# A change to a kernel

A Trainium2 kernel in raw Bass. Each change is traced through the code before it is run; then its result is given, and at the end why.

## The inputs

The reference program's inputs, by name, type and shape:

~~~text
x: float32 [16, 100, 256]
ctx_768: float32 [16, 361, 192]
mask_BxS_bk0: bool [16, 100]
g_xattn: float32 [2]
g_ffn: float32 [2]
L0_xattn_Wq: float32 [256, 256]
L0_xattn_Wkv: float32 [512, 192]
L0_ffn_gate_w: float32 [256, 8]
L0_ffn_w1: float32 [8, 256, 1024]
L0_ffn_b1: float32 [8, 1024]
L0_ffn_w2: float32 [8, 1024, 256]
L0_ffn_b2: float32 [8, 256]
L1_xattn_w_q: float32 [256, 256]
L1_xattn_b_q: float32 [256]
L1_xattn_w_k: float32 [192, 256]
L1_xattn_b_k: float32 [256]
L1_xattn_w_v: float32 [192, 256]
L1_xattn_b_v: float32 [256]
L1_xattn_w_o: float32 [256, 256]
L1_xattn_b_o: float32 [256]
L1_ffn_w1: float32 [256, 1024]
L1_ffn_b1: float32 [1024]
L1_ffn_w2: float32 [1024, 256]
L1_ffn_b2: float32 [256]
~~~

## The kernel

This version passes the check below. Parts that the changes do not touch are left out, as marked.

~~~python
from contextlib import ExitStack
import concourse.bass as bass
from concourse import mybir
F32 = mybir.dt.float32
BF16 = mybir.dt.bfloat16
U8 = mybir.dt.uint8
U32 = mybir.dt.uint32
ALU = mybir.AluOpType
ACT = mybir.ActivationFunctionType
AX = mybir.AxisListType
B, S, C = 16, 100, 256
SC, CC = 361, 192
NH, D = 16, 16
G = C // 128
# ... lines 15 to 17 left out
KEYS = (128, 128, 105)
KSTEP = 128
HI, LO = 128, CC - 128
Q_PART = (1, 2, 3, 1, 2, 1)
K_PART = (1, 1, 1, 2, 2, 3)
SLOTS = len(Q_PART)
SROWS = SLOTS * D
MROWS = SROWS + 3
SW = S + SC
RING, AHEAD, P_BUFS = 3, 2, 2
CHUNK = 4
CHUNKS = NH // CHUNK
VW, VS, VPAD = 32, 17, 15
PAD = 32
E, F, TOP = 8, 1024, 2
FT = F // 128
W2A = 1
FIX = 256.0
ROUND = 1.5 * 2.0 ** 23 / FIX
SEG = 0.25
SEG_ROUND = 1.5 * 2.0 ** 23 * SEG
QUAD = 4
class Shared:
    pass
def setup_phase(nc, t, sh):
    with ExitStack() as ctx:
        def sb(name, shape, dt=F32):
            return ctx.enter_context(nc.sbuf_tensor(name, shape, dt))
        def sem(name):
            return ctx.enter_context(nc.semaphore(name))
# ... lines 48 to 57 left out
        loaded = sem("small_loaded")
# ... lines 59 to 63 left out
        with nc.Block() as block:
            @block.sync
            def _(sp):
# ... lines 67 to 72 stand in the diff
                sp.dma_start(eb1_rows[:], t["e_b1"].rearrange("e (f p) -> (e f) p", p=128)).then_inc(loaded, 16)
                sp.dma_start(fb1_rows[:], t["f_b1"].rearrange("(f p) -> f p", p=128)).then_inc(loaded, 16)
            @block.gpsimd
# ... lines 76 to 81 stand in the diff
                                       pattern=[[-1, 128]], channel_multiplier=1).then_inc(ident_made, 1)
            @block.scalar
            def _(act):
                for part in range(2):
                    half = slice(part * B // 2, (part + 1) * B // 2)
                    act.dma_start(sh.x[:, half, :], t["x"][half, :, :].rearrange("b s c -> s b c"))\
                        .then_inc(x_loaded[part], 16)
# ... lines 89 to 98 stand in the diff
            def _(pe):
# ... lines 100 to 105 left out
                for n in range(2 * G):
                    pe.transpose(ps[0:HI, 1, n * 128:(n + 1) * 128], wkv_rows[:, n, 0:HI], sh.ident[:])\
                        .then_inc(turned, 1)
                    pe.transpose(ps[0:LO, 2, n * 128:(n + 1) * 128], wkv_rows[:, n, HI:CC], sh.ident[:])\
# ... lines 110 to 112 left out
                pe.transpose(ps[:, 3, 64:64 + E * FT], eb1_rows[:], sh.ident[0:E * FT, 0:E * FT]).then_inc(turned, 1)
                pe.transpose(ps[:, 3, 192:192 + FT], fb1_rows[:], sh.ident[0:FT, 0:FT]).then_inc(turned, 1)
# ... lines 115 to 122 stand in the diff
                    if b % (B // 2) == 0:
                        dve.wait_ge(x_loaded[b // (B // 2)], 16)
                    dve.bn_stats(stats[:, b, :], sh.x[:, b, :]).then_inc(stats_done, 1)
                dve.wait_ge(loaded, 5 * 16)
# ... lines 127 to 134 left out
def rstd_steps(nc, sh, ctx, name):
    rstd_steps_done = ctx.enter_context(nc.semaphore(f"{name}_rstd_steps"))
    rooted = ctx.enter_context(nc.semaphore(f"{name}_rooted"))
    def on_vector(dve):
        dve.tensor_scalar(sh.rstd[:], sh.mv[:, :, 1], EPS, None, ALU.add).then_inc(rstd_steps_done, 1)
# ... lines 140 to 142 left out
    def on_scalar(act):
# ... lines 144 to 152 stand in the diff
        def psum(name, shape):
# ... lines 154 to 160 stand in the diff
        qf = sb("qf", [128, G, S])
        qrest = sb("qrest", [128, G, S])
        krest = sb("krest", [128, G, SC])
        parts = [sb(f"parts{p}", [128, SLOTS, G, SW], BF16) for p in range(2)]
        stack = [sb(f"stack{r}", [MROWS, NH * SW + PAD], BF16) for r in range(RING)]
        v = [sb(f"v{p}", [128, 3, NH * VS + VPAD]) for p in range(2)]
# ... lines 167 to 176 left out
        if not first_layer:
            oT = sb("oT", [128, G, S])
            biased = sb("biased", [S, C])
        scaled = sb("scaled", [S, B])
        rows_ps = psum("rows_ps", [128, 2, 512])
# ... lines 182 to 188 stand in the diff
        xn_made = sem("xn_made")
        xnT_ps = sem("xnT_ps")
# ... lines 191 to 204 left out
        stacked = [[sem(f"stacked{r}_{half}") for half in range(2)] for r in range(RING)]
        m_in = [sem(f"max_rows_in{r}") for r in range(RING)]
# ... lines 207 to 219 left out
        if not first_layer:
# ... lines 221 to 223 left out
            out_read = sem("out_read")
        rstd_vector, rstd_scalar = rstd_steps(nc, sh, ctx, f"att{layer}")
        EXP = 3 * CHUNKS
        FILL = 16 * HG // 2
        ORDER = [g * HG + hh for hh in range(HG) for g in range(G)]
        def of_head(r, h, first, width):
            return slice(h * SW + first, h * SW + first + width)
        def by_head(r):
            return stack[r][:, 0:NH * SW].rearrange("p (h w) -> p h w", w=SW)
        def stages(b):
            return 0 <= b + AHEAD < B, 0 <= b < B, 0 <= b - 1 < B, 0 <= b - 2 < B
        STEPS = range(-AHEAD, B + 2)
# ... lines 236 to 247 stand in the diff
                        sp.wait_ge(st_made, EXP * (n - RING) + (half + 1) * EXP // 2)
# ... lines 249 to 263 stand in the diff
                        sp.wait_ge(q_cut, 4 * (n + 1))
                        sp.wait_ge(repeated, 3 * (n + 1))
                        sp.wait_ge(k2_made, n + 1)
# ... lines 267 to 276 stand in the diff
                        .then_inc(k3_made, 1)
            @block.scalar
            def _(act):
                rstd_scalar(act)
                def read_v(n, kt):
                    rows = KEYS[kt]
# ... lines 283 to 292 left out
                def read_ctxT(n):
                    act.wait_ge(cT_ps, 2 * n + 1)
                    act.activation(ctxT[n % 2][0:LO, 1, :], a_ps[0:LO, 0, 0:SC], ACT.Copy).then_inc(cT_made, 1)
                    act.wait_ge(cT_ps, 2 * n + 2)
                    act.activation(ctxT[n % 2][:, 0, :], a_ps[:, 1, 0:SC], ACT.Copy).then_inc(cT_made, 1)
                def first_k(n):
                    act.wait_ge(k_ps, 2 * (n + 1))
                    if n >= 2:
                        for half in range(2):
                            act.wait_ge(stacked[(n - 2) % RING][half], FILL * ((n - 2) // RING + 1))
                    act.activation(parts[n % 2][:, 0, :, S:SW], a_ps[:, :, 0:SC], ACT.Copy).then_inc(k1_made, 1)
                def second_k(n):
                    act.wait_ge(krest_made, n + 1)
                    act.activation(parts[n % 2][:, 3:5, :, S:SW], krest[:].unsqueeze(1).to_broadcast([128, 2, G, SC]),
# ... lines 307 to 312 left out
                def max_rows(n):
                    r = n % RING
                    act.wait_ge(mT_ps, n + 1)
                    if n >= 1:
                        act.wait_ge(m_in[(n - 1) % RING], 16 * ((n - 1) // RING + 1))
                    act.activation(mT[:], a_ps[0:3 * NH, 1, :].bitcast(BF16)[:, 0:S], ACT.Copy).then_inc(mT_made, 1)
                    act.wait_ge(mT_made, n + 1)
                    if n >= RING:
                        act.wait_ge(st_made, EXP * (n - RING + 1))
                    act.dma_start(by_head(r)[SROWS:MROWS, :, 0:S], mT[:]).then_inc(m_in[r], 16)
                def exponentials(n, c):
                    if CHUNKS * n + c >= P_BUFS:
                        act.wait_ge(pv_done, CHUNKS * n + c - P_BUFS + 1)
                    for kt, rows in enumerate(KEYS):
# ... lines 327 to 329 left out
                def read_oT(n):
# ... lines 331 to 337 stand in the diff
                    if finish:
# ... lines 339 to 363 left out
            def _(pe):
# ... lines 365 to 423 left out
                def turn_sums(n):
# ... lines 425 to 428 left out
                    for c in range(CHUNKS):
                        last = pe.transpose(a_ps[0:S, 0, c * 128:(c + 1) * 128], oT4[:, c * S:(c + 1) * S],
                                            sh.ident[:])
                    last.then_inc(o_turned, 1)
                def turn_o(n):
# ... lines 434 to 438 left out
                    for g in range(G):
                        last = pe.transpose(a_ps[:, 1, g * S:(g + 1) * S], o[:, g * 128:(g + 1) * 128],
                                            sh.ident[0:S, 0:S])
                    last.then_inc(oT_ps, 1)
                def project_out(n):
                    pe.wait_ge(oT_made, n + 1)
                    for c in range(G):
                        last = pe.matmul(a_ps[0:S, 1, 0:C], oT[:, c, :], sh.wo1[:, c, :],
                                         start=(c == 0), stop=(c == G - 1))
                    last.then_inc(out_ps, 1)
                def row_scores(n, i):
                    r = n % RING
                    pairs = NH // 2
                    if i % (pairs // 2) == 0:
                        pe.wait_ge(stacked[r][i // (pairs // 2)], FILL * (n // RING + 1))
                    if pairs * n + i >= 1:
                        pe.wait_ge(rows_read, pairs * n + i)
                    for j in range(2):
                        h = ORDER[2 * i + j]
                        last = pe.matmul(rows_ps[:, j, 0:SC], stack[r][0:SROWS, of_head(r, h, 0, 128)],
                                         stack[r][0:SROWS, of_head(r, h, S, SC)], start=True, stop=True)
                    last.then_inc(rows_made, 1)
                def scores_T(n, c):
# ... lines 462 to 467 stand in the diff
                        elif EXP * n + 3 * c - 3 + kt >= 0:
                            pe.wait_ge(exp_done, EXP * n + 3 * c - 3 + kt + 1)
                        for j in range(CHUNK):
                            h = ORDER[c * CHUNK + j]
                            last = pe.matmul(st_ps[:, kt, j * S:(j + 1) * S],
                                             stack[r][:, of_head(r, h, S + kt * KSTEP, 128)],
                                             stack[r][:, of_head(r, h, 0, S)], start=True, stop=True)
                        last.then_inc(st_made, 1)
                def weighted_sums(n, c):
# ... lines 477 to 481 left out
                    for kt, rows in enumerate(KEYS):
                        pe.wait_ge(exp_done, EXP * n + 3 * c + kt + 1)
                        for j in range(CHUNK):
                            at = ORDER[c * CHUNK + j] * VS
                            last = pe.matmul(o_ps[j * VW:(j + 1) * VW, c * S:(c + 1) * S],
                                             v[n % 2][0:rows, kt, at:at + VW],
# ... lines 488 to 495 stand in the diff
                    if rows:
# ... lines 497 to 543 left out
                    if finish and not first_layer:
# ... lines 545 to 550 stand in the diff
                else:
                    dve.tensor_copy(scaled[:], sh.rstd[:]).then_inc(scaled_ready, 1)
                dve.wait_ge(scaled_ready, 1)
                def normalise(n):
                    if n >= 1:
                        dve.wait_ge(xnT_ps, n)
# ... lines 557 to 568 stand in the diff
                    dve.wait_ge(q_ps, n + 1)
                    if first_layer:
                        dve.tensor_copy(qf[:].rearrange("p g s -> p (g s)"), o_ps[:, 0:G * S])\
                            .then_inc(qf_made, 1)
                    else:
                        dve.tensor_tensor(qf[:], o_ps[:, 0:G * S].rearrange("p (g s) -> p g s", g=G),
                                          sh.bq1[:].unsqueeze(2).to_broadcast([128, G, S]), ALU.add)\
                            .then_inc(qf_made, 1)
                def cut_q(n, piece):
                    if piece == 0:
                        dve.wait_ge(qf_made, n + 1)
                        if n >= 2:
                            for half in range(2):
                                dve.wait_ge(stacked[(n - 2) % RING][half], FILL * ((n - 2) // RING + 1))
                        dve.tensor_copy(q_slot(n, 0), qf[:]).then_inc(q_cut, 1)
                        return
                    dve.wait_ge(q_cut, 4 * n + piece)
                    if piece == 1:
                        dve.tensor_tensor(qrest[:], qf[:], q_slot(n, 0), ALU.subtract).then_inc(q_cut, 1)
                    elif piece == 2:
                        dve.tensor_copy(q_slot(n, 1), qrest[:]).then_inc(q_cut, 1)
                    else:
                        dve.tensor_tensor(q_slot(n, 2), qrest[:], q_slot(n, 1), ALU.subtract).then_inc(q_cut, 1)
# ... lines 592 to 607 left out
                def normalise_sums(n):
                    dve.wait_ge(o_turned, n + 1)
                    per_head = a_ps[0:S, 0, :].rearrange("p (h w) -> p h w", w=VW)
                    dve.reciprocal(rden[:], per_head[:, :, D]).then_inc(rden_made, 1)
# ... lines 612 to 614 left out
                    dve.tensor_tensor(o[:].rearrange("p (g hh d) -> p hh g d", g=G, d=D),
                                      per_head[:, :, 0:D].rearrange("p (hh g) d -> p hh g d", g=G),
                                      rden[:].rearrange("p (hh g) -> p hh g", g=G).unsqueeze(3)
                                      .to_broadcast([S, HG, G, D]), ALU.mult).then_inc(o_made, 1)
# ... lines 619 to 716 left out
def normalise_all(nc, sh, ctx, block_name, xnT_all, xn4, tr_ps, mean_to=None):
    xn_made = ctx.enter_context(nc.semaphore(f"{block_name}_xn_made"))
    xn_turned = ctx.enter_context(nc.semaphore(f"{block_name}_xn_turned"))
    xnT_made = ctx.enter_context(nc.semaphore(f"{block_name}_xnT_made"))
    mean_made = None
    if mean_to is not None:
        mean_made = ctx.enter_context(nc.semaphore(f"{block_name}_mean_made"))
        turn_ready = ctx.enter_context(nc.semaphore(f"{block_name}_turn_ready"))
        turn = ctx.enter_context(nc.sbuf_tensor(f"{block_name}_turn", [S, S + 1], F32))
    rstd_vector, rstd_scalar = rstd_steps(nc, sh, ctx, block_name)
    W = S if mean_to is None else S + 1
# ... lines 728 to 746 left out
    def on_tensor(pe):
        if mean_to is not None:
            pe.wait_ge(turn_ready, 2)
        def one(pair, bank, first):
            if not first:
                pe.wait_ge(xnT_made, pair - 1)
                if mean_to is not None:
                    pe.wait_ge(mean_made, pair - 1)
            for j in range(2):
                pe.wait_ge(xn_made, 2 * pair + j + 1)
                pe.sem_inc(sh.tick, 1)
                for g in range(G):
                    rows = xn4[:, 2 * bank + j, g * 128:(g + 1) * 128]
                    at = (g * 2 + j) * W
                    if mean_to is None:
                        last = pe.transpose(tr_ps[:, bank, at:at + S], rows, sh.ident[0:S, 0:S])
                    else:
                        last = pe.matmul(tr_ps[:, bank, at:at + W], rows, turn[:], start=True, stop=True)
            last.then_inc(xn_turned, 1)
        run(one, pe)
    def on_scalar(act):
# ... lines 768 to 770 left out
        def one(pair, bank, first):
            act.wait_ge(xn_turned, pair + 1)
# ... lines 773 to 775 left out
            if mean_to is not None:
                act.activation(mean_to[:, :, bass.ds(2 * pair, 2)],
                               blocks(bank)[:, :, :, S],
# ... lines 779 to 785 stand in the diff
        def sem(name):
            return ctx.enter_context(nc.semaphore(name))
        w2b = sb("w2b", [128, FT - W2A, E, C])
        b2 = sb("b2", [S, E, C])
# ... lines 790 to 810 left out
        h_ps = ctx.enter_context(nc.psum_tensor("h_ps", [128, 2 * TOP, 512], F32))
        t_ps = ctx.enter_context(nc.psum_tensor("t_ps", [128, 2, 512], F32))
        y_ps = ctx.enter_context(nc.psum_tensor("y_ps", [128, TOP, 512], F32))
# ... lines 814 to 826 left out
        hid_made = sem("hid_made")
# ... lines 828 to 831 left out
        y_read = sem("y_read")
# ... lines 833 to 836 left out
        with nc.Block() as block:
            @block.sync
            def _(sp):
# ... lines 840 to 848 stand in the diff
                pool.dma_start(b2[:], t["e_b2"].partition_broadcast(S)).then_inc(b2_in, 16)
# ... lines 850 to 856 left out
            def _(act):
# ... lines 858 to 860 left out
                def copy_hidden(k, j):
                    act.wait_ge(h_made, k + 1)
                    act.activation(hid[j][:].rearrange("p (a n) -> p a n", a=2),
                                   h_ps[0:S, 2 * j:2 * j + 2, :], ACT.Copy).then_inc(hid_made, 1)
# ... lines 865 to 939 left out
            def _(dve):
# ... lines 941 to 976 left out
                def add_output(b, j):
                    e = dve.value_load(at_row[0:1, bass.ds(TOP * b + j, 1)], min_val=0, max_val=E - 1)
                    n = 7 * b + 2 * j
                    w = weight_all[:, bass.ds(TOP * b + j, 1)]
                    xb = sh.x[:, b, :]
                    if j == 1:
                        dve.wait_ge(x_steps, n)
                    dve.scalar_tensor_tensor(out=xb, in0=b2[:, e, :], scalar=w, in1=xb, op0=ALU.mult, op1=ALU.add)\
                        .then_inc(x_steps, 1)
                    dve.wait_ge(y_made, TOP * b + j + 1)
                    dve.wait_ge(x_steps, n + 1)
                    dve.scalar_tensor_tensor(out=xb, in0=y_ps[0:S, j, 0:C], scalar=w, in1=xb, op0=ALU.mult,
                                             op1=ALU.add).then_inc(x_steps, 1)
                    dve.wait_ge(x_steps, n + 2)
                    dve.sem_inc(y_read, 1)
                    if j == 1:
                        dve.sem_inc(tick, 1)
                        dve.bn_stats(stats[:], xb).then_inc(x_steps, 1)
                        dve.wait_ge(x_steps, n + 3)
                        dve.sem_inc(tick, 1)
                        dve.bn_aggr(mv_now[:], stats[:]).then_inc(x_steps, 1)
                        dve.wait_ge(x_steps, n + 4)
                        dve.tensor_scalar(sh.mv[:, b, :], mv_now[:], 1.0, None, ALU.mult).then_inc(x_steps, 1)
# ... lines 1000 to 1008 left out
def fixed_point_phase(nc, sh, w1, w2, b2, weights_in, out_dram):
    with ExitStack() as ctx:
        def sb(name, shape, dt=F32):
            return ctx.enter_context(nc.sbuf_tensor(name, shape, dt))
        def sem(name):
            return ctx.enter_context(nc.semaphore(name))
        N = QUAD * S
        QUADS = B // QUAD
        TILES = FT * QUADS
# ... lines 1018 to 1037 stand in the diff
        seg_made = sem("seg_made")
        offset_made = sem("offset_made")
        ends_made = sem("ends_made")
        rise_made = sem("rise_made")
        risen = sem("risen")
# ... lines 1043 to 1050 stand in the diff
        on_vector, on_tensor, on_scalar, xnT_made, _ = normalise_all(nc, sh, ctx, "fixed", xnT_all, xn4, t_ps)
        with nc.Block() as block:
# ... lines 1053 to 1065 stand in the diff
                    if k >= H_BANKS:
                        pe.wait_ge(raw_made, k - H_BANKS + 1)
                    for g in range(G):
                        last = pe.matmul(h_ps[:, f % H_BANKS, 0:N], w1[:, g, f * 128:(f + 1) * 128],
                                         xnT_all[:, g, QUAD * q:QUAD * (q + 1), :],
                                         start=(g == 0), stop=(g == G - 1))
                    last.then_inc(h_made, 1)
                def output_tiles(k):
# ... lines 1074 to 1084 stand in the diff
                    if k >= LAG:
                        output_tiles(k - LAG)
            @block.scalar
            def _(act):
# ... lines 1089 to 1109 stand in the diff
                add_bias(0)
                fix(0)
                for k in range(TILES):
                    if k + 1 < TILES:
                        add_bias(k + 1)
                        fix(k + 1)
                    segment_ends(k)
# ... lines 1117 to 1177 stand in the diff
                        segment(k)
                    if 2 <= k:
                        fix_hidden(k - 2)
# ... lines 1181 to 1201 stand in the diff
        def sb(name, shape, dt=F32, scope=ctx):
            return scope.enter_context(nc.sbuf_tensor(name, shape, dt))
        sh = Shared()
        sh.x = sb("x", [S, B, C])
        sh.mv = sb("mv", [S, B, 2])
        sh.rstd = sb("rstd", [S, B])
        sh.keep = sb("keep", [S, B])
        sh.tg = sb("tg", [128, 4])
# ... lines 1210 to 1225 stand in the diff
        with ExitStack() as experts:
            w1 = sb("expert_w1", [128, G, E, F], scope=experts)
            w2a = sb("expert_w2a", [128, W2A, E, C], scope=experts)
            def load_experts(sp, par, pair):
                sp.dma_start(w1[:, par, pair, :], t["e_w1"][pair, par * 128:(par + 1) * 128, :]).then_inc(w1_in, 16)
                if par == 1:
                    sp.dma_start(w2a[:, :, pair, :],
# ... lines 1233 to 1259 stand in the diff
        "L0_ffn_gate_w": "gate_w", "L0_ffn_w1": "e_w1", "L0_ffn_b1": "e_b1", "L0_ffn_w2": "e_w2", "L0_ffn_b2": "e_b2",
        "L1_xattn_w_q": "w_q", "L1_xattn_b_q": "b_q", "L1_xattn_w_k": "w_k", "L1_xattn_b_k": "b_k",
        "L1_xattn_w_v": "w_v", "L1_xattn_b_v": "b_v", "L1_xattn_w_o": "w_o", "L1_xattn_b_o": "b_o",
        "L1_ffn_w1": "f_w1", "L1_ffn_b1": "f_b1", "L1_ffn_w2": "f_w2", "L1_ffn_b2": "f_b2"}
# ... lines 1264 to 1278 left out
~~~

## The check

Each version is built for the chip and then run in the instruction-level simulator with its race detector on. The run must end, and the outputs must be finite and agree with the reference within bounds. A version can fail by a data race, a semaphore race, a deadlock, NaN or inf, wrong values, a read of memory that it has not written, or a refusal by the build. The simulator fills memory that was never written with NaN and refuses most reads of bytes that still belong to an earlier tile.

## Change 1, to the kernel above

~~~diff
--- before.py
+++ after.py
@@ -67,6 +67,8 @@
                 sp.dma_start(wq_rows[:], t["Wq"].rearrange("(g p) c -> p g c", p=128)).then_inc(weights_loaded, 16)
                 sp.dma_start(wkv_rows[:], t["Wkv"].rearrange("(g p) c -> p g c", p=128))\
                     .then_inc(weights_loaded, 16)
+                for n in range(2):
+                    load_context(sp, sh, t["ctx"], n, sh.ctx_in[0])
                 sp.dma_start(mask_u8[:], t["mask"]).then_inc(loaded, 16)
                 sp.dma_start(gates[:, 0:2], t["g_xattn"].partition_broadcast(128)).then_inc(loaded, 16)
                 sp.dma_start(gates[:, 2:4], t["g_ffn"].partition_broadcast(128)).then_inc(loaded, 16)
@@ -76,6 +78,7 @@
             def _(pool):
                 pool.memset(sh.ident[:], 0.0).then_inc(ident_made, 1)
                 pool.memset(sh.identb[:], 0.0).then_inc(ident_made, 1)
+                pool.memset(sh.oneb[:], 1.0)
                 pool.wait_ge(ident_made, 2)
                 for m in (sh.ident, sh.identb):
                     pool.affine_select(out=m[:], in_=m[:], compare_op=ALU.not_equal, fill=1.0, base=0,
@@ -89,10 +92,10 @@
                 act.wait_ge(loaded, 5 * 16)
                 act.activation(sh.tg[:], gates[:], ACT.Tanh)
                 act.wait_ge(turned, 4)
-                act.activation(sh.wq0[:].rearrange("p c (o n) -> p c o n", o=G),
+                act.activation(sh.wq[:].rearrange("p c (o n) -> p c o n", o=G),
                                ps[:, 0, :].rearrange("p (c o n) -> p c o n", c=G, o=G), ACT.Copy)
                 act.wait_ge(turned, 4 + 8)
-                for n, w in ((0, sh.wk0), (1, sh.wv0)):
+                for n, w in ((0, sh.wk), (1, sh.wv)):
                     act.activation(w[0:HI, 0, :], ps[0:HI, 1, n * C:(n + 1) * C], ACT.Copy)
                     act.activation(w[0:LO, 1, :], ps[0:LO, 2, n * C:(n + 1) * C], ACT.Copy)
             @block.tensor
@@ -115,8 +118,8 @@
             @block.vector
             def _(dve):
                 dve.memset(sh.ones[:], 1.0)
-                dve.memset(sh.wk0[LO:LO + 1, 1, :], 0.0)
-                dve.memset(sh.wv0[LO:LO + 1, 1, :], 0.0)
+                dve.memset(sh.wk[LO:LO + 1, 1, :], 0.0)
+                dve.memset(sh.wv[LO:LO + 1, 1, :], 0.0)
                 dve.memset(sh.gelu_bias[:, 0:1], -SEG_ROUND)
                 dve.memset(sh.gelu_bias[:, 1:2], SEG - SEG_ROUND)
                 for b in range(B):
@@ -144,9 +147,14 @@
         act.wait_ge(rstd_steps_done, 1)
         act.activation(sh.rstd[:], sh.rstd[:], ACT.Sqrt).then_inc(rooted, 1)
     return on_vector, on_scalar
-def attention_phase(nc, sh, ctx_dram, layer, extra_loads, extra_start):
+def load_context(sp, sh, ctx_dram, n, loaded):
+    p = n % 2
+    sp.dma_start(sh.context[:, p, 0:2, :], ctx_dram[n, 0:2 * KSTEP, :].rearrange("(t p) c -> p t c", p=KSTEP))\
+        .then_inc(loaded[p], 16)
+    sp.dma_start(sh.context[0:KEYS[2], p, 2, :], ctx_dram[n, 2 * KSTEP:SC, :]).then_inc(loaded[p], 16)
+def attention_phase(nc, sh, ctx_dram, layer, ctx_in, extra_loads, extra_start):
     first_layer = layer == 0
-    wq, wk, wv = (sh.wq0, sh.wk0, sh.wv0) if first_layer else (sh.wq1, sh.wk1, sh.wv1)
+    wq, wk, wv = sh.wq, sh.wk, sh.wv
     with ExitStack() as ctx:
         def sb(name, shape, dt=F32):
             return ctx.enter_context(nc.sbuf_tensor(f"{name}_{layer}", shape, dt))
@@ -154,7 +162,7 @@
             return ctx.enter_context(nc.psum_tensor(f"{name}_{layer}", shape, F32))
         def sem(name):
             return ctx.enter_context(nc.semaphore(f"{name}_{layer}"))
-        context = sb("context", [128, 2, 3, CC])
+        context = sh.context
         ctxT = [sb(f"ctxT{p}", [128, 2, SC]) for p in range(2)]
         xn = sb("xn", [S, C])
         xnT = sb("xnT", [128, G, S])
@@ -182,7 +190,7 @@
         a_ps = psum("a_ps", [128, 2, 512])
         st_ps = psum("st_ps", [128, 3, 512])
         o_ps = psum("o_ps", [128, 512])
-        ctx_in = [sem(f"context_loaded{p}") for p in range(2)]
+        ones_rows = sem("ones_rows")
         presets = sem("presets")
         stack_preset = sem("stack_preset")
         scaled_ready = sem("scaled_ready")
@@ -236,12 +244,10 @@
         with nc.Block() as block:
             @block.sync
             def _(sp):
-                def load_context(n):
-                    p = n % 2
-                    sp.dma_start(context[:, p, 0:2, :],
-                                 ctx_dram[n, 0:2 * KSTEP, :].rearrange("(t p) c -> p t c", p=KSTEP))\
-                        .then_inc(ctx_in[p], 16)
-                    sp.dma_start(context[0:KEYS[2], p, 2, :], ctx_dram[n, 2 * KSTEP:SC, :]).then_inc(ctx_in[p], 16)
+                def preset_ones(r):
+                    sp.dma_start(by_head(r)[SROWS:MROWS, :, S:SW],
+                                 sh.oneb[0:MROWS - SROWS, :].unsqueeze(1).to_broadcast([MROWS - SROWS, NH, SC]))\
+                        .then_inc(stack_preset, 16)
                 def fill_stack(n, half):
                     r = n % RING
                     if n >= RING:
@@ -249,15 +255,12 @@
                     for hh in range(half * HG // 2, (half + 1) * HG // 2):
                         sp.dma_start(by_head(r)[0:SROWS, hh:NH:HG, :], parts[n % 2][hh * D:(hh + 1) * D, :, :, :])\
                             .then_inc(stacked[r][half], 16)
-                load_context(0)
-                load_context(1)
-                extra_start(sp)
                 for b in STEPS:
                     project, rows, attend, finish = stages(b)
                     n = b + AHEAD
                     if project and n + 2 < B:
                         sp.wait_ge(cT_ps, 2 * (n + 1))
-                        load_context(n + 2)
+                        load_context(sp, sh, ctx_dram, n + 2, ctx_in)
                     if rows:
                         extra_loads(sp, b % 2, b // 2)
                     if project:
@@ -267,10 +270,12 @@
                         sp.wait_ge(k3_made, n + 1)
                         for half in range(2):
                             fill_stack(n, half)
+                        if n < RING:
+                            preset_ones(n)
+                        if n == 0:
+                            extra_start(sp)
             @block.gpsimd
             def _(pool):
-                for r in range(RING):
-                    pool.memset(by_head(r)[SROWS:MROWS, :, S:SW], 1.0).then_inc(stack_preset, 1)
                 for n in range(B):
                     pool.wait_ge(k2_made, n + 1)
                     pool.tensor_tensor(parts[n % 2][:, 5, :, S:SW], krest[:], parts[n % 2][:, 3, :, S:SW], ALU.subtract)\
@@ -331,7 +336,6 @@
                     act.wait_ge(oT_ps, n + 1)
                     act.activation(oT[:].rearrange("p g s -> p (g s)"), a_ps[:, 1, 0:G * S], ACT.Copy)\
                         .then_inc(oT_made, 1)
-                act.wait_ge(presets, RING + 4)
                 for b in STEPS:
                     project, rows, attend, finish = stages(b)
                     n, m, f = b + AHEAD, b - 1, b - 2
@@ -462,6 +466,10 @@
                     r = n % RING
                     if c == 0:
                         pe.wait_ge(m_in[r], 16 * (n // RING + 1))
+                        if n == 0:
+                            pe.wait_ge(presets, RING + 4)
+                        if n < RING:
+                            pe.wait_ge(stack_preset, 16 * (n + 1))
                     for kt in range(3):
                         if c == 0 and n + 1 < B:
                             pe.wait_ge(v_made, 3 * (n + 1) + kt + 1)
@@ -488,8 +496,7 @@
                                              probs[c % P_BUFS][0:rows, kt, j * S:(j + 1) * S],
                                              start=(kt == 0), stop=(kt == 2))
                     last.then_inc(pv_done, 1)
-                pe.wait_ge(presets, RING + 4)
-                pe.wait_ge(stack_preset, RING)
+                pe.wait_ge(ones_rows, 2)
                 for b in STEPS:
                     project, rows, attend, finish = stages(b)
                     n, m, f = b + AHEAD, b - 1, b - 2
@@ -545,6 +552,8 @@
                         project_out(f)
             @block.vector
             def _(dve):
+                for p in range(2):
+                    dve.memset(ctxT[p][LO:LO + 1, 1, :], 1.0).then_inc(ones_rows, 1)
                 rstd_vector(dve)
                 if first_layer:
                     dve.tensor_tensor(scaled[:], sh.rstd[:], sh.keep[:], ALU.mult).then_inc(scaled_ready, 1)
@@ -557,12 +566,12 @@
                     dve.tensor_scalar(xn[:], sh.x[:, n, :], sh.mv[:, n, 0:1], scaled[:, n:n + 1],
                                       ALU.subtract, ALU.mult).then_inc(xn_made, 1)
                 normalise(0)
-                for p in range(2):
-                    dve.memset(ctxT[p][LO:LO + 1, 1, :], 1.0).then_inc(presets, 1)
                 for r in range(RING):
                     dve.memset(stack[r][:, NH * SW:], 0.0).then_inc(presets, 1)
                 for p in range(2):
-                    dve.memset(v[p][:], 1.0).then_inc(presets, 1)
+                    dve.memset(v[p][:, :, 0:NH * VS].rearrange("p k (h w) -> p k h w", w=VS)[:, :, :, D], 1.0)\
+                        .then_inc(presets, 1)
+                    dve.memset(v[p][:, :, NH * VS:], 1.0).then_inc(presets, 1)
                 def q_slot(n, slot):
                     return parts[n % 2][:, slot, :, 0:S]
                 def read_q(n):
@@ -779,7 +788,7 @@
                                ACT.Copy).then_inc(mean_made, 1)
         run(one, act)
     return on_vector, on_tensor, on_scalar, xnT_made, mean_made
-def experts_phase(nc, t, sh, w1, w2a, w1_in):
+def experts_phase(nc, t, sh, w1, w2a, w1_in, load_later):
     with ExitStack() as ctx:
         def sb(name, shape, dt=F32):
             return ctx.enter_context(nc.sbuf_tensor(name, shape, dt))
@@ -840,9 +849,13 @@
                 for e in range(E):
                     sp.dma_start(w2b[:, :, e, :], t["e_w2"][e, W2A * 128:F, :].rearrange(on_partitions, p=128))\
                         .then_inc(w2b_in, 16)
+                for n in range(2):
+                    load_context(sp, sh, t["ctx"], n, sh.ctx_in[1])
+                load_later(sp)
                 sp.wait_ge(route, 6)
                 sp.dma_start(at_row[:], best_at[:, 0:TOP]).then_inc(at_in, 16)
                 sp.dma_start(weight_row[:], weight[:]).then_inc(row_in, 16)
+                sp.wait_ge(sh.later, 10 * 16)
             @block.gpsimd
             def _(pool):
                 pool.dma_start(gate_w[:], t["gate_w"].rearrange("(g p) e -> p g e", p=128)).then_inc(gate_in, 16)
@@ -1018,20 +1031,22 @@
         H_BANKS = 2
         RING_H = 4
         LAG = 4
+        DEEP = 3
+        PAIRS = QUAD // 2
         xnT_all = sb("xnT_all_f", [128, G, B, S])
         xn4 = sb("xn4_f", [S, 4, C])
-        raw = [sb(f"raw{p}", [128, N]) for p in range(2)]
-        fixed = [sb(f"fixed{p}", [128, N]) for p in range(2)]
-        seg = [sb(f"seg{p}", [128, N]) for p in range(2)]
-        g0 = [sb(f"g0_{p}", [128, N]) for p in range(2)]
-        g1 = [sb(f"g1_{p}", [128, N]) for p in range(2)]
-        chord = [sb(f"chord{p}", [128, N]) for p in range(2)]
+        raw = [sb(f"raw{p}", [128, N]) for p in range(DEEP)]
+        fixed = [sb(f"fixed{p}", [128, N]) for p in range(DEEP)]
+        seg = [sb(f"seg{p}", [128, N]) for p in range(DEEP)]
+        g0 = [sb(f"g0_{p}", [128, N]) for p in range(DEEP)]
+        g1 = [sb(f"g1_{p}", [128, N]) for p in range(DEEP)]
+        chord = [sb(f"chord{p}", [128, N]) for p in range(DEEP)]
         hidden = [sb(f"hidden{r}", [128, N]) for r in range(RING_H)]
         round_bias = sb("round_bias", [128, 1])
-        y = [sb(f"y{i}", [S, C]) for i in range(QUAD)]
+        y = [sb(f"y{i}", [S, 2, C]) for i in range(PAIRS)]
         t_ps = ctx.enter_context(nc.psum_tensor("t_ps_f", [128, 2, 512], F32))
         h_ps = ctx.enter_context(nc.psum_tensor("h_ps_f", [128, H_BANKS, 512], F32))
-        y_ps = ctx.enter_context(nc.psum_tensor("y_ps_f", [128, QUAD, 512], F32))
+        y_ps = ctx.enter_context(nc.psum_tensor("y_ps_f", [128, 2, PAIRS, 2, C], F32))
         h_made = sem("h_made_f")
         raw_made = sem("raw_made")
         fixed_made = sem("fixed_made")
@@ -1043,8 +1058,8 @@
         chord_made = sem("chord_made")
         hid_made = sem("hid_made_f")
         out_made = sem("out_made_f")
+        pair_made = sem("pair_made_f")
         y_read = sem("y_read_f")
-        y_rounded = sem("y_rounded")
         x_final = sem("x_final")
         consts = sem("consts_f")
         stored = sem("stored")
@@ -1053,13 +1068,13 @@
             @block.sync
             def _(sp):
                 for b in range(B):
-                    sp.wait_ge(x_final, b + 1)
+                    sp.wait_ge(x_final, b // 2 + 1)
                     sp.dma_start(out_dram[b, :, :], sh.x[:, b, :]).then_inc(stored, 16)
                 sp.wait_ge(stored, 16 * B)
             @block.tensor
             def _(pe):
                 on_tensor(pe)
-                pe.wait_ge(weights_in, 16 * 3)
+                pe.wait_ge(weights_in, 16 * 4)
                 pe.wait_ge(xnT_made, B // 2)
                 def hidden_tile(k):
                     q, f = k // FT, k % FT
@@ -1074,11 +1089,15 @@
                     q, f = k // FT, k % FT
                     pe.wait_ge(hid_made, k + 1)
                     for i in range(QUAD):
-                        if f == 0 and q >= 1:
-                            pe.wait_ge(y_read, QUAD * (q - 1) + i + 1)
-                        last = pe.matmul(y_ps[0:S, i, 0:C], hidden[k % RING_H][:, i * S:(i + 1) * S], w2[:, f, :],
-                                         start=(f == 0), stop=(f == FT - 1))
-                    last.then_inc(out_made, 1)
+                        if f == 0 and i % 2 == 0:
+                            if q >= 2:
+                                pe.wait_ge(y_read, PAIRS * (q - 2) + i // 2 + 1)
+                            pe.matmul(y_ps[0:S, q % 2, i // 2, :, :], sh.ones[0:1, 0:S], b2[:], start=True, stop=False)
+                        last = pe.matmul(y_ps[0:S, q % 2, i // 2, i % 2, :], hidden[k % RING_H][:, i * S:(i + 1) * S],
+                                         w2[:, f, :], start=False, stop=(f == FT - 1 and i % 2 == 1))
+                        if f == FT - 1 and i == 1:
+                            last.then_inc(pair_made, 1)
+                    last.then_inc(out_made if f < FT - 1 else pair_made, 1)
                 for k in range(TILES + LAG):
                     if k < TILES:
                         hidden_tile(k)
@@ -1089,21 +1108,21 @@
                 on_scalar(act)
                 act.wait_ge(consts, 1)
                 def add_bias(k):
-                    f, p = k % FT, k % 2
+                    f, p = k % FT, k % DEEP
                     act.wait_ge(h_made, k + 1)
                     act.activation(raw[p][:], h_ps[:, f % H_BANKS, 0:N], ACT.Identity, bias=sh.fb1[:, f:f + 1])\
                         .then_inc(raw_made, 1)
                 def fix(k):
-                    p = k % 2
+                    p = k % DEEP
                     act.wait_ge(raw_made, k + 1)
-                    if k >= 2:
-                        act.wait_ge(offset_made, k - 1)
+                    if k >= DEEP:
+                        act.wait_ge(offset_made, k - DEEP + 1)
                     act.activation(fixed[p][:], raw[p][:], ACT.Identity, bias=round_bias[:]).then_inc(fixed_made, 1)
                 def segment_ends(k):
-                    p = k % 2
+                    p = k % DEEP
                     act.wait_ge(seg_made, k + 1)
-                    if k >= 2:
-                        act.wait_ge(chord_made, k - 1)
+                    if k >= DEEP:
+                        act.wait_ge(chord_made, k - DEEP + 1)
                     for n, g in enumerate((g0, g1)):
                         act.activation(g[p][:], seg[p][:], ACT.Gelu, bias=sh.gelu_bias[:, n:n + 1])\
                             .then_inc(ends_made, 1)
@@ -1117,61 +1136,63 @@
             @block.gpsimd
             def _(pool):
                 for k in range(TILES):
-                    p = k % 2
+                    p = k % DEEP
                     pool.wait_ge(ends_made, 2 * (k + 1))
                     pool.tensor_tensor(g1[p][:], g1[p][:], g0[p][:], ALU.subtract).then_inc(rise_made, 1)
             @block.vector
             def _(dve):
                 on_vector(dve)
                 dve.memset(round_bias[:], ROUND).then_inc(consts, 1)
-                dve.wait_ge(weights_in, 16 * 3)
+                dve.wait_ge(weights_in, 16 * 4)
                 def segment(k):
-                    p = k % 2
+                    p = k % DEEP
                     dve.wait_ge(fixed_made, k + 1)
-                    if k >= 2:
-                        dve.wait_ge(ends_made, 2 * (k - 1))
+                    if k >= DEEP:
+                        dve.wait_ge(ends_made, 2 * (k - DEEP + 1))
                     dve.tensor_scalar(seg[p][:], fixed[p][:], ROUND + SEG / 2, SEG_ROUND, ALU.subtract, ALU.add)\
                         .then_inc(seg_made, 1)
                 def offset(k):
-                    p = k % 2
+                    p = k % DEEP
                     dve.wait_ge(seg_made, k + 1)
-                    if k >= 2:
-                        dve.wait_ge(hid_made, k - 1)
+                    if k >= DEEP:
+                        dve.wait_ge(hid_made, k - DEEP + 1)
                     dve.scalar_tensor_tensor(out=chord[p][:], in0=seg[p][:], scalar=SEG_ROUND, in1=fixed[p][:],
                                              op0=ALU.subtract, op1=ALU.subtract).then_inc(offset_made, 1)
                 def rise(k):
-                    p = k % 2
+                    p = k % DEEP
                     dve.wait_ge(offset_made, k + 1)
                     dve.wait_ge(rise_made, k + 1)
                     dve.scalar_tensor_tensor(out=chord[p][:], in0=chord[p][:], scalar=ROUND, in1=g1[p][:],
                                              op0=ALU.add, op1=ALU.mult).then_inc(risen, 1)
                 def make_chord(k):
-                    p = k % 2
+                    p = k % DEEP
                     dve.wait_ge(risen, k + 1)
                     dve.scalar_tensor_tensor(out=chord[p][:], in0=chord[p][:], scalar=-1 / SEG, in1=g0[p][:],
                                              op0=ALU.mult, op1=ALU.add).then_inc(chord_made, 1)
                 def fix_hidden(k):
-                    p = k % 2
+                    p = k % DEEP
                     dve.wait_ge(chord_made, k + 1)
                     if k >= RING_H:
-                        dve.wait_ge(out_made, k - RING_H + 1)
+                        free = k - RING_H + 1
+                        if free % FT == 0:
+                            dve.wait_ge(pair_made, PAIRS * (free // FT))
+                        else:
+                            dve.wait_ge(out_made, free - free // FT)
                     dve.tensor_scalar(hidden[k % RING_H][:], chord[p][:], ROUND, ROUND, ALU.add, ALU.subtract)\
                         .then_inc(hid_made, 1)
                 def read_output(q, i):
-                    if i == 0:
-                        dve.wait_ge(out_made, FT * (q + 1))
-                    dve.tensor_tensor(y[i][:], y_ps[0:S, i, 0:C], b2[:], ALU.add).then_inc(y_read, 1)
-                def round_output(q, i):
-                    b = QUAD * q + i
-                    dve.wait_ge(y_read, b + 1)
-                    dve.tensor_scalar(y[i][:], y[i][:], ROUND, ROUND, ALU.add, ALU.subtract)\
-                        .then_inc(y_rounded, 1)
+                    n = PAIRS * q + i
+                    dve.wait_ge(pair_made, n + 1)
+                    if n >= PAIRS:
+                        dve.wait_ge(x_final, n - PAIRS + 1)
+                    dve.tensor_scalar(y[i][:], y_ps[0:S, q % 2, i, :, :], ROUND, ROUND, ALU.add, ALU.subtract)\
+                        .then_inc(y_read, 1)
                 def add_output(q, i):
-                    b = QUAD * q + i
-                    dve.wait_ge(y_rounded, b + 1)
-                    dve.scalar_tensor_tensor(out=sh.x[:, b, :], in0=y[i][:], scalar=sh.tg[0:S, 3:4],
-                                             in1=sh.x[:, b, :], op0=ALU.mult, op1=ALU.add).then_inc(x_final, 1)
-                READS = {3: (0, 1), 4: (2, 3)}
+                    n = PAIRS * q + i
+                    b = QUAD * q + 2 * i
+                    dve.wait_ge(y_read, n + 1)
+                    dve.scalar_tensor_tensor(out=sh.x[:, b:b + 2, :], in0=y[i][:], scalar=sh.tg[0:S, 3:4],
+                                             in1=sh.x[:, b:b + 2, :], op0=ALU.mult, op1=ALU.add).then_inc(x_final, 1)
                 for k in range(TILES + 2):
                     q, f = k // FT, k % FT
                     if k < TILES:
@@ -1181,21 +1202,16 @@
                     if 1 <= k <= TILES:
                         rise(k - 1)
                     if q >= 1 and k < TILES:
-                        for i in READS.get(f, ()):
-                            read_output(q - 1, i)
-                        if f >= 4:
-                            round_output(q - 1, f - 4)
+                        if f in (4, 6):
+                            read_output(q - 1, (f - 4) // 2)
                     if k < TILES:
                         offset(k)
                     if 1 <= k <= TILES:
                         make_chord(k - 1)
-                    if q >= 1 and k < TILES and f >= 4:
-                        add_output(q - 1, f - 4)
-                for i in range(QUAD):
+                    if q >= 1 and k < TILES and f in (5, 7):
+                        add_output(q - 1, (f - 5) // 2)
+                for i in range(PAIRS):
                     read_output(QUADS - 1, i)
-                for i in range(QUAD):
-                    round_output(QUADS - 1, i)
-                for i in range(QUAD):
                     add_output(QUADS - 1, i)
 def flamingo_kernel(nc, t, out_dram):
     with ExitStack() as ctx:
@@ -1210,16 +1226,19 @@
         sh.ident = sb("ident", [128, 128])
         sh.identb = sb("identb", [128, 128], BF16)
         sh.ones = sb("ones", [1, 128])
+        sh.oneb = sb("oneb", [MROWS - SROWS, SC], BF16)
+        sh.context = sb("context", [128, 2, 3, CC])
         sh.gelu_bias = sb("gelu_bias", [128, 2])
         sh.eb1 = sb("eb1", [128, E, FT])
         sh.fb1 = sb("fb1", [128, FT])
         sh.bq1 = sb("bq1", [128, G])
         sh.bo1 = sb("bo1", [S, C])
-        sh.wq0, sh.wk0, sh.wv0 = sb("wq0", [128, G, C]), sb("wk0", [128, 2, C]), sb("wv0", [128, 2, C])
-        sh.wq1, sh.wk1, sh.wv1 = sb("wq1", [128, G, C]), sb("wk1", [128, 2, C]), sb("wv1", [128, 2, C])
+        sh.wq, sh.wk, sh.wv = sb("wq0", [128, G, C]), sb("wk0", [128, 2, C]), sb("wv0", [128, 2, C])
         sh.wo1 = sb("wo1", [128, G, C])
         sh.tick = ctx.enter_context(nc.semaphore("tick"))
         sh.later = ctx.enter_context(nc.semaphore("layer1_loaded"))
+        sh.ctx_in = [[ctx.enter_context(nc.semaphore(f"context_loaded{p}_{layer}")) for p in range(2)]
+                     for layer in range(2)]
         w1_in = ctx.enter_context(nc.semaphore("expert_w_in"))
         ffn_in = ctx.enter_context(nc.semaphore("ffn_w_in"))
         setup_phase(nc, t, sh)
@@ -1233,27 +1252,27 @@
                                  t["e_w2"][pair, 0:W2A * 128, :].rearrange("(f p) n -> p f n", p=128))\
                         .then_inc(w1_in, 16)
             def load_later(sp):
-                for tile, w in ((sh.wk1, t["w_k"]), (sh.wv1, t["w_v"])):
+                for tile, w in ((sh.wk, t["w_k"]), (sh.wv, t["w_v"])):
                     sp.dma_start(tile[0:HI, 0, :], w[0:HI, :]).then_inc(sh.later, 16)
                     sp.dma_start(tile[0:LO, 1, :], w[HI:CC, :]).then_inc(sh.later, 16)
-                sp.dma_start(sh.wk1[LO:LO + 1, 1, :], t["b_k"].unsqueeze(0)).then_inc(sh.later, 16)
-                sp.dma_start(sh.wv1[LO:LO + 1, 1, :], t["b_v"].unsqueeze(0)).then_inc(sh.later, 16)
-                sp.dma_start(sh.wq1[:], t["w_q"].rearrange("(g p) c -> p g c", p=128)).then_inc(sh.later, 16)
+                sp.dma_start(sh.wk[LO:LO + 1, 1, :], t["b_k"].unsqueeze(0)).then_inc(sh.later, 16)
+                sp.dma_start(sh.wv[LO:LO + 1, 1, :], t["b_v"].unsqueeze(0)).then_inc(sh.later, 16)
+                sp.dma_start(sh.wq[:], t["w_q"].rearrange("(g p) c -> p g c", p=128)).then_inc(sh.later, 16)
                 sp.dma_start(sh.wo1[:], t["w_o"].rearrange("(g p) c -> p g c", p=128)).then_inc(sh.later, 16)
                 sp.dma_start(sh.bq1[:], t["b_q"].rearrange("(g p) -> p g", p=128),
                              allow_slow_non_contiguous=True).then_inc(sh.later, 16)
                 sp.dma_start(sh.bo1[:], t["b_o"].partition_broadcast(S)).then_inc(sh.later, 16)
-                sp.wait_ge(sh.later, 10 * 16)
-            attention_phase(nc, sh, t["ctx"], 0, load_experts, load_later)
-            experts_phase(nc, t, sh, w1, w2a, w1_in)
+            attention_phase(nc, sh, t["ctx"], 0, sh.ctx_in[0], load_experts, lambda sp: None)
+            experts_phase(nc, t, sh, w1, w2a, w1_in, load_later)
         f_w1 = sb("ffn_w1", [128, G, F])
         f_w2 = sb("ffn_w2", [128, FT, C])
-        f_b2 = sb("ffn_b2", [S, C])
+        f_b2 = sb("ffn_b2", [1, 2, C])
         def load_ffn(sp):
             sp.dma_start(f_w1[:], t["f_w1"].rearrange("(g p) n -> p g n", p=128)).then_inc(ffn_in, 16)
             sp.dma_start(f_w2[:], t["f_w2"].rearrange("(f p) n -> p f n", p=128)).then_inc(ffn_in, 16)
-            sp.dma_start(f_b2[:], t["f_b2"].partition_broadcast(S)).then_inc(ffn_in, 16)
-        attention_phase(nc, sh, t["ctx"], 1, lambda sp, par, pair: None, load_ffn)
+            for j in range(2):
+                sp.dma_start(f_b2[:, j, :], t["f_b2"].unsqueeze(0)).then_inc(ffn_in, 16)
+        attention_phase(nc, sh, t["ctx"], 1, sh.ctx_in[1], lambda sp, par, pair: None, load_ffn)
         fixed_point_phase(nc, sh, f_w1, f_w2, f_b2, ffn_in, out_dram)
 _INS = {"x": "x", "ctx_768": "ctx", "mask_BxS_bk0": "mask", "g_xattn": "g_xattn", "g_ffn": "g_ffn",
         "L0_xattn_Wq": "Wq", "L0_xattn_Wkv": "Wkv",
~~~

### Trace

1. The diff in order:
- Setup: SP loads contexts 0 and 1 into `sh.context`, counting on `sh.ctx_in[0]`. Pool memsets `sh.oneb`. Layer weights become `sh.wq/wk/wv`.
- Attention: `load_context` is global, `context` is shared, and `ones_rows` is new. The ones rows 96:99 of each `stack[r]` now come by DMA from `sh.oneb`, with 16 per DMA on `stack_preset`. `extra_start` moves. The Pool memsets and ACT's `presets` wait go. PE's waits are split. `v` is preset only in column D and the pad.
- Experts: contexts and layer 1 weights are loaded, and SP waits for `sh.later` 160.
- Fixed point: `DEEP = 3` buffers, bias by matmul, `y_ps` `[128,2,2,2,256]`, `pair_made`, paired reads and final adds.
- Top: allocations, `f_b2` `[1,2,C]`, and 4 FFN loads.

2. Who fills `sh.context`? Setup issues two DMAs for p=0 and two for p=1, 32 per semaphore. Load n+2 follows `sp.wait_ge(cT_ps, 2 * (n + 1))`, so PE has already consumed context n before that slot is counted or written again. Layer 1 has its own pair of semaphores, and its first two contexts' loads are issued in the experts block, after layer 0's block. The slots are disjoint and each semaphore's rounds are ordered.

3. Can the shared weights be overwritten while in use? `load_later` writes `sh.wk`, `sh.wv` and `sh.wq` in the experts block, after the attention block that reads them. It holds 4 halves, 2 bias rows, wq, wo1, bq1 and bo1, ten DMAs or 160. That matches the wait, and layer 1 starts after it.

4. Is the `presets` count still right? DVE gives 3 for the stack pads, plus 2 for each of two `v` buffers, total 7 = `RING + 4`. The ctxT ones moved to `ones_rows`, 2 increments, and PE waits for 2 at its start. ACT writes ctxT rows 0:64 in plane 1 and DVE writes row 64, so they are disjoint.

5. Does PE read a pad too early? Row scores use columns h*461 to h*461+460 and rows 0:96, all from `fill_stack`. `scores_T` at h=15, kt=2 ends 23 columns past 16*461, inside the 32-wide pad, after `presets` 7 at n=0, c=0. Weighted sums read v up to 255+32 = 287 = 272+15, with columns D and the pad preset. Their `exp_done` waits put them behind that first score. The columns that `read_v` writes are left out; head width D=16 beside the ones at 16 fits the new strided memset.

6. The ones rows by DMA. Source `sh.oneb[0:3, :]` is written in setup. The destination is `[3, 16, 361]`, columns S:SW, disjoint from the max rows 0:S and the pad. A source may repeat. The operand shapes agree: MROWS-SROWS = 3.

7. What does each `stack_preset` wait prove? SP:
`if n < RING: preset_ones(n)`, each `.then_inc(stack_preset, 16)`.
PE: `pe.wait_ge(stack_preset, 16 * (n + 1))` for n = 0, 1, 2.
SP trips: b=-2 issues the DMA for r=0, b=-1 for r=1, b=0 for r=2. Between them SP waits for `q_cut`, `repeated`, `k2_made`, `k3_made` of the next n, and for `cT_ps`. None of these depends on the ones DMA of the previous n having completed.

8. PE attends n=0 at b=1 (`m = b - 1`). Its `rows` stage at b=0 and the projections through n=2 come earlier, so the three ones DMAs may all have been issued by then. The wait for 16 can then be met by the 16 of r=0, by that of r=1, or by a mixture. The Trainium skill, in "DMA: Bandwidth & Descriptors", says completion is not FIFO per issuing engine and that two in-flight DMAs sharing a semaphore can let a lower threshold pass before the earlier one landed.

9. Does another edge order r=0's DMA before r=1's increment? `stacked[0]` counts only the fill DMAs, issued before it. `m_in[0]` counts ACT's max-row DMA. `extra_start` issues loads only. `fill_stack(n >= 3)` waits for `st_made`, which comes after PE's wait, too late. No edge is printed. The wait for 48 at n=2 would be exact, as all three are then needed. The waits for 16 and 32 are not exact. The neighbours `m_in`, `stacked` and `ctx_in` each use one semaphore per slot. The suspicion stands: PE's wait for 16 does not prove that r=0's DMA has landed.

10. PSUM in the fixed phase: t_ps 2 banks, h_ps 2, y_ps 2*2*2*256*4 = 8192 bytes = 4 banks, total 8. Each pair is exactly one bank. The bias matmul with K=1, M=100, N=512 uses `start=True` and covers both halves; later ones use `start=False`, so bits are cleared once. Reuse at q>=2 waits for `y_read` 2*(q-2)+i//2+1, the reader of the same bank.

11. Counts: per q, `out_made` gains 7 and `pair_made` 2. In `fix_hidden`, k=4 gives free=1, `out_made` 1; k=11 gives free=8, `pair_made` 2; k=12 gives free=9, `out_made` 8 = 7+1. The last, k=31, gives free=28, `out_made` 25 = 28-3. All exact.

12. Deadlock at DVE k=12? `read_output(0,0)` needs tile 7's pair, which PE makes at its trip 11 after `hidden_tile(11)`. That needs `raw_made` 10, from ACT's trip 8, and `hid_made` 8, from DVE trip 9. All come before DVE's trip 12. The DEEP waits such as `offset_made` k-2 at k=3 ask for tile 0's offset, the same buffer. `y[i]` is rewritten after `x_final` n-1, its previous reader. SP's store waits for b//2+1.

13. Weights: w1, w2 and two b2 copies give 64 on `ffn_in`, matching `16 * 4` in PE and DVE. The moved context is offset by three dropped weight tiles of 2 KiB each. The fixed phase grows by about 9.6 KiB, and its total cannot be formed from the printed lines.

14. Forecast. The one fault met is steps 7 to 9: a shared DMA semaphore with intermediate thresholds. A detector meets it at PE's first `scores_T` in layer 0, as a wait that different increments can satisfy. The remaining doubt is whether the simulator treats one queue's DMAs as ordered.

Verdict before the run: it fails with a semaphore race (chance of passing: 22 in 100).

### Result

The version failed with a semaphore race.

~~~text
SemaphoreRace: PE (I-1576) waits for semaphore $118 stack_preset_0 >= 16, which can be met by SP (I-205) (incremented it to 16) and also by SP (I-238) (incremented it to 48): on hardware the wait may pass after either.
~~~

## Trying a fix

Steps 7 to 9 found this: PE I-1576 is the n = 0 wait for `stack_preset_0` at 16, and SP's I-205 and I-238, reaching 16 and 48, are unordered ones DMAs. One semaphore per ring slot makes each wait name its own DMA.

~~~diff
--- before.py
+++ after.py
@@ -193,5 +193,5 @@
         ones_rows = sem("ones_rows")
         presets = sem("presets")
-        stack_preset = sem("stack_preset")
+        stack_preset = [sem(f"stack_preset{r}") for r in range(RING)]
         scaled_ready = sem("scaled_ready")
         xn_made = sem("xn_made")
@@ -248,5 +248,5 @@
                     sp.dma_start(by_head(r)[SROWS:MROWS, :, S:SW],
                                  sh.oneb[0:MROWS - SROWS, :].unsqueeze(1).to_broadcast([MROWS - SROWS, NH, SC]))\
-                        .then_inc(stack_preset, 16)
+                        .then_inc(stack_preset[r], 16)
                 def fill_stack(n, half):
                     r = n % RING
@@ -470,5 +470,5 @@
                             pe.wait_ge(presets, RING + 4)
                         if n < RING:
-                            pe.wait_ge(stack_preset, 16 * (n + 1))
+                            pe.wait_ge(stack_preset[r], 16)
                     for kt in range(3):
                         if c == 0 and n + 1 < B:
~~~

Each slot's semaphore receives one increment of 16 in a layer, so PE's wait for 16 can be met only by the ones DMA of that slot; later uses of the slot leave rows 96:99 alone. Two more semaphores are held in each layer. The main remaining risk is a fault hidden behind this early stop, in layer 1's shared weights and context or in the three-deep fixed phase, whose printed counts agree. Chance of passing: 82 in 100.

The patched version stopped with an error in the simulator.

~~~text
RuntimeError: Attempt to update semaphore #114 fixed_rstd_steps but uncleared and last updated by turned
~~~

### A second try, on top of the first

The first fault no longer shows, but the first patch fell short: its list takes two more semaphores in each layer, four in all. The new message says that #114, now `fixed_rstd_steps`, was last updated by `turned`, a setup semaphore, and never cleared. Numbers therefore are reused by a later phase, likely once fresh ones run out. Change 1 itself had added `ones_rows` in both layers, two more; `pair_made` replaced `y_rounded` and `ctx_in` only moved. A repair can order the ones rows without extra semaphores. One `stack_preset` does so if PE waits at n = 0 for all three DMAs, `16 * RING`; the first message shows that I-238, which reached 48, is not held back by PE's wait. `presets`, incremented only by DVE, can count the ctxT rows first, so `ones_rows` goes too.

~~~diff
--- before.py
+++ after.py
@@ -191,7 +191,6 @@
         st_ps = psum("st_ps", [128, 3, 512])
         o_ps = psum("o_ps", [128, 512])
-        ones_rows = sem("ones_rows")
         presets = sem("presets")
-        stack_preset = [sem(f"stack_preset{r}") for r in range(RING)]
+        stack_preset = sem("stack_preset")
         scaled_ready = sem("scaled_ready")
         xn_made = sem("xn_made")
@@ -248,5 +247,5 @@
                     sp.dma_start(by_head(r)[SROWS:MROWS, :, S:SW],
                                  sh.oneb[0:MROWS - SROWS, :].unsqueeze(1).to_broadcast([MROWS - SROWS, NH, SC]))\
-                        .then_inc(stack_preset[r], 16)
+                        .then_inc(stack_preset, 16)
                 def fill_stack(n, half):
                     r = n % RING
@@ -468,7 +467,6 @@
                         pe.wait_ge(m_in[r], 16 * (n // RING + 1))
                         if n == 0:
-                            pe.wait_ge(presets, RING + 4)
-                        if n < RING:
-                            pe.wait_ge(stack_preset[r], 16)
+                            pe.wait_ge(presets, 2 + RING + 4)
+                            pe.wait_ge(stack_preset, 16 * RING)
                     for kt in range(3):
                         if c == 0 and n + 1 < B:
@@ -497,5 +495,5 @@
                                              start=(kt == 0), stop=(kt == 2))
                     last.then_inc(pv_done, 1)
-                pe.wait_ge(ones_rows, 2)
+                pe.wait_ge(presets, 2)
                 for b in STEPS:
                     project, rows, attend, finish = stages(b)
@@ -554,5 +552,5 @@
             def _(dve):
                 for p in range(2):
-                    dve.memset(ctxT[p][LO:LO + 1, 1, :], 1.0).then_inc(ones_rows, 1)
+                    dve.memset(ctxT[p][LO:LO + 1, 1, :], 1.0).then_inc(presets, 1)
                 rstd_vector(dve)
                 if first_layer:
~~~

The printed semaphore total returns to that of the passing kernel, so no number should be reused. The wait for 48 needs all three DMAs and is exact. `presets` reaches 2 after the ctxT rows and 9 after all DVE memsets, whose increments keep DVE's order. The risks are a left-out user of `presets`, an allocation rule other than the likely one, and the part of the fixed phase that the last run did not reach. Chance of passing: 84 in 100.

The patched version passed the check.

The run confirms that both faults are gone in the simulator; the patched version was not run on a chip. The patch cures the race: 48 needs all three DMAs. Slot 0 now waits for the ones DMAs of slots 1 and 2 as well. Dropping `ones_rows` was not tested alone. The message itself shows that number 114 was reused; that it was reused because fresh numbers ran out stays a guess. "leave rows 96:99 alone" is false: `max_rows` rewrites columns 0:S.

## Why change 1 failed

The deciding rule is the message's own: a wait that can be met by one unordered producer's increment and also by another's proves neither of them. The DMA page of the Trainium skill agrees, wanting one semaphore per in-flight slot. Before the change, PE's `pe.wait_ge(stack_preset, RING)` asked for the full sum of the Pool memsets.

On a chip the count can run ahead of the data. By the page's rule, an outermost dim of 3 gives k=3, so each DMA posts 13 at once; two in flight make 26, past 16, before any data lands. That count alone does not show PE that the rows of `stack[0]` have landed. Not run.

The second fault has its rule in the simulator's error: a semaphore may not be updated while its number still holds an earlier semaphore's uncleared count. That semaphores added for ordering count against one supply for the whole kernel is inferred, from the version with fewer of them that passed; the allocation rule is not printed.

The trace in hindsight. Steps 7 to 9 decided it, and their finding on the wait holds. Step 13 has a slip in units that does not bear on the verdict: six more buffers of 400 fp32 values are 9600 bytes per partition, about 9.4 KiB and not 9.6. Step 8 names only r=0, r=1 or a mixture for the 16; the message also shows a third DMA's increment. The result settles the doubt in step 14 only for the increments of these ones DMAs on one semaphore: the checker does not take them as ordered. Steps 5 and 13 leaned on left-out lines, the columns of `read_v` and the space total; the patched version keeps both parts unchanged, so neither failed this check. The trace tallied PSUM and the counts but not the semaphores held, and a want of fresh semaphore numbers is the likely reason for the first patch's error.

To carry over. When a preset moves from compute-engine memsets to several DMAs on one semaphore, check each increment that a wait does not count: it is safe if it is ordered after the wait, or after the increments that the wait counts. If neither holds, the wait does not prove that the DMAs it is meant for have landed, even when one engine issued them all; a wait for the full sum leaves no increment uncounted. Before adding semaphores as the cure, count those that the whole kernel already takes.
